# A change to a kernel

A Trainium2 kernel in Tile for eight cores. Each change is traced through the code before it is run; then its result is given, and at the end why.

## The inputs

From the reference program:

~~~python
kernel_name = 'mk_seq_preln_d1_jaxref_r4_d5dede'
_drawn_inputs = setup_float32
def setup_float32(seed: int=0):
    np.random.seed(seed)
    _w = jnp.asarray
    def _L0_attn_setup():
        import math
        import jax, jax.numpy as jnp
        import numpy as np
        D_MODEL = 256
        N_HEADS = 16
        HEAD_DIM = D_MODEL // N_HEADS
        B, L = (1, 1024)
        def _slopes(n_heads):
            ratio = 2.0 ** (-8.0 / n_heads)
            return jnp.asarray([ratio ** (i + 1) for i in range(n_heads)], dtype=jnp.float32)
        key = jax.random.key(0)
        ks = jax.random.split(key, 5)
        scale = 1.0 / math.sqrt(D_MODEL)
        return {'x': jax.random.normal(ks[0], (B, L, D_MODEL), dtype=jnp.float32), 'q_w': jax.random.normal(ks[1], (D_MODEL, D_MODEL), dtype=jnp.float32) * scale, 'k_w': jax.random.normal(ks[2], (D_MODEL, D_MODEL), dtype=jnp.float32) * scale, 'v_w': jax.random.normal(ks[3], (D_MODEL, D_MODEL), dtype=jnp.float32) * scale, 'o_w': jax.random.normal(ks[4], (D_MODEL, D_MODEL), dtype=jnp.float32) * scale}
    _L0_attn_in = _L0_attn_setup()
    def _L0_ffn_setup():
        import jax, jax.numpy as jnp
        import numpy as np
        B, S, D, F, E = (8, 256, 256, 1024, 8)
        EPS = 1e-05
        key = jax.random.key(0)
        ks = jax.random.split(key, 4)
        s = 0.02
        return {'input_features': jax.random.normal(ks[0], (B, S, D), jnp.float32), 'centroids': jax.random.normal(ks[1], (E, D), jnp.float32) * 0.1, 'ln_g': jnp.ones((E, D), jnp.float32), 'ln_b': jnp.zeros((E, D), jnp.float32), 'w1': jax.random.normal(ks[2], (E, D, F), jnp.float32) * s, 'b1': jnp.zeros((E, F), jnp.float32), 'w2': jax.random.normal(ks[3], (E, F, D), jnp.float32) * s, 'b2': jnp.zeros((E, D), jnp.float32)}
    _L0_ffn_in = _L0_ffn_setup()
    _d = {'L0_attn_x': _L0_attn_in['x'], 'L0_attn_q_w': _L0_attn_in['q_w'], 'L0_attn_k_w': _L0_attn_in['k_w'], 'L0_attn_v_w': _L0_attn_in['v_w'], 'L0_attn_o_w': _L0_attn_in['o_w'], 'L0_ffn_centroids': _L0_ffn_in['centroids'], 'L0_ffn_ln_g': _L0_ffn_in['ln_g'], 'L0_ffn_ln_b': _L0_ffn_in['ln_b'], 'L0_ffn_w1': _L0_ffn_in['w1'], 'L0_ffn_b1': _L0_ffn_in['b1'], 'L0_ffn_w2': _L0_ffn_in['w2'], 'L0_ffn_b2': _L0_ffn_in['b2']}
    _x0 = _d['L0_attn_x']
    _d['L0_attn_x'] = jax.random.normal(jax.random.fold_in(jax.random.key(0), 1), (4, 1024, 256), dtype=_x0.dtype)
    del _x0
    return _d
def setup_float32(seed=0):
    import zlib
    import numpy as np
    out = dict(_drawn_inputs(seed))
    spreads = {'L0_ffn_ln_g': (1.0, 0.6),
     'L0_ffn_ln_b': (0.0, 0.8),
     'L0_ffn_b1': (0.0, 0.41),
     'L0_ffn_b2': (0.0, 0.1)}
    factors = {}
    for name, (base, spread) in spreads.items():
        noise = np.random.default_rng([zlib.crc32(name.encode()), seed]).standard_normal(out[name].shape)
        drawn = base * np.exp(spread * noise) if base else spread * noise
        out[name] = jnp.asarray(drawn.astype(out[name].dtype))
    for name, factor in factors.items():
        out[name] = (out[name] * factor).astype(out[name].dtype)
    return out
def setup_inputs():
    return {k: jnp.asarray(v).astype(jnp.bfloat16) for k, v in setup_float32(0).items()}
~~~

## The kernel

This version passes the check below. Parts that the changes do not touch are left out, as marked.

~~~python
import numpy as np
import ml_dtypes
import concourse.bass as bass
import concourse.tile as tile
from concourse import mybir
BF = mybir.dt.bfloat16
F32 = mybir.dt.float32
I16 = mybir.dt.int16
U32 = mybir.dt.uint32
A = mybir.ActivationFunctionType
# ... lines 11 to 19 stand in the diff
    return np.asarray(a, dtype=np.float32).astype(ml_dtypes.bfloat16)
def _const_tables():
# ... lines 22 to 28 stand in the diff
        kaux[32 * i + 16] = (k // 128) * 128
        kaux[32 * i + 17] = (k // 128) * 128
        kaux[32 * i + 18] = k % 128
# ... lines 32 to 34 left out
    qtab = np.zeros((2, 1024), np.float32)
    qtab[0, 0:512] = 1.0
    qtab[1, 0:512] = 2 * np.arange(512) + 64
    for h in range(NH):
        s = np.float32(4.0 * ratio ** (h + 1))
        hi = np.float32(_bf(s))
        lo = np.float32(_bf(s - hi))
        r = 512 + 32 * h
        qtab[0, r + 16 : r + 20] = [hi, lo, hi, lo]
        qtab[1, r + 20] = -s
    main = np.concatenate([ident, upper, ones, base], axis=1)
# ... lines 46 to 52 stand in the diff
    return _bf(main), _bf(kaux), _bf(qtab), _bf(mask), iota, _bf(lim)
def kernel(tc, ins, outs):
    nc = tc.nc
    V, S, T, G = nc.vector, nc.scalar, nc.tensor, nc.gpsimd
    x = ins["L0_attn_x"]
# ... lines 58 to 68 left out
    with (
        tc.tile_pool(name="cst", bufs=1) as cp,
        tc.tile_pool(name="wk", bufs=2) as wp,
        tc.tile_pool(name="ps", bufs=2, space=bass.MemoryType.PSUM) as pp,
    ):
# ... lines 74 to 77 left out
        xt = cp.tile([128, 8, 256], BF, name="xt")
# ... lines 79 to 91 left out
        nc.scalar.dma_start(wqn[:], ins["L0_attn_q_w"].rearrange("(a p) n -> p a n", p=128))
        nc.sync.dma_start(xt[:, 4:8], xr[:, 4:8])
        nc.sync.dma_start(qtab[0:2], qtab_d[:, :])
        nc.sync.dma_start(wv[:], ins["L0_attn_v_w"].rearrange("(a p) n -> p a n", p=128))
# ... lines 96 to 100 left out
        nc.sync.dma_start(ow[:], ins["L0_attn_o_w"].rearrange("(a p) n -> p a n", p=128))
        cent = cp.tile([8, 256], BF, name="cent")
        nc.sync.dma_start(cent[:], ins["L0_ffn_centroids"][:, :])
        gb = cp.tile([8, 2, 256], BF, name="gb")
        nc.sync.dma_start(gb[:, 0], ins["L0_ffn_ln_g"][:, :])
# ... lines 106 to 122 stand in the diff
        base2 = cm[:, 384:400]
        eps = cp.tile([128, 1], F32, name="eps")
        G.memset(eps[:], EPS)
        eps2 = cp.tile([128, 1], F32, name="eps2")
        G.memset(eps2[:], EPS * EPS)
# ... lines 128 to 141 left out
        gbT = cp.tile([128, 2, 2, 8], BF, name="gbT")
        gbF = cp.tile([128, 2, 2, 8], F32, name="gbF")
        b1T = cp.tile([128, 8, 8], F32, name="b1T")
# ... lines 145 to 151 stand in the diff
        pdi = [0]
        def next_pd():
            pdi[0] += 1
            return pds[(pdi[0] - 1) % NPD]
        MAKE = {
            "m": lambda: pm()[:],
# ... lines 158 to 165 stand in the diff
            pass
        ops = []
        def op(alts, fn, deps=(), reads=(), alloc=(), rel=0, mode="F", warm=True, boost=0, cols=None):
            o = Op()
            o.cols = (alts["PE"] * 1.9 if cols is None else cols) if "PE" in alts else 0
            o.alts, o.fn, o.alloc, o.rel, o.mode, o.warm, o.boost = alts, fn, alloc, rel, mode, warm, boost
            o.reads = [(r if isinstance(r, tuple) else (r, 0)) for r in reads if r is not None]
            o.deps = list(dict.fromkeys([d for d in deps if d is not None] + [r[0] for r in o.reads]))
            o.nuse = [0] * len(alloc)
            o.succ = []
            for p, i in o.reads:
                p.nuse[i] += 1
            for d in o.deps:
                d.succ.append(o)
            o.idx = len(ops)
            o.done = False
            ops.append(o)
            return o
        def cpy(e, dst, src):
            if e is S:
                S.copy(dst, src)
            else:
                e.tensor_copy(dst, src)
        def bank(t):
            return t if len(t.shape) == 2 else t[:, 0]
        ANY = ("m", "s")
        def f_pad(w, wn):
            def f(e, t):
                e.tensor_copy(w[:, :, :, 0:16], wn[:].rearrange("p a (h r) -> p a h r", r=16))
# ... lines 195 to 204 left out
        for q in range(4):
            mv = cp.tile([128, 2, 2], F32, name=f"mv{q}")
# ... lines 207 to 226 left out
            def f_tr(e, t, q=q):
                pt = bank(t[0]).bitcast(BF)[:, 0:512].rearrange("p (a n t) -> p a n t", a=2, n=2)
# ... lines 229 to 285 left out
        def f_ct(e, t):
            pt = bank(t[0]).bitcast(BF)
# ... lines 288 to 292 left out
        def f_cte(e, t):
            pt = bank(t[0]).bitcast(BF)
# ... lines 295 to 298 left out
        def f_ow(e, t):
            pt = bank(t[0]).bitcast(BF).rearrange("p (a n t) -> p a n t", a=2, n=4)
# ... lines 301 to 321 left out
        def f_xo(e, t):
            pt = bank(t[0]).bitcast(BF).rearrange("p (a n t) -> p a n t", a=2, n=4)
# ... lines 324 to 326 left out
        def f_xoe(e, t):
            cpy(e, xoT[:].rearrange("p a (n t) -> p a n t", n=4), bank(t[0]).bitcast(BF).rearrange("p (a n t) -> p a n t", a=2, n=4))
        c1 = op({"DVE": 540}, f_c1, rel=11000)
# ... lines 330 to 332 left out
        ct = op({"PE": 450}, f_ct, deps=[c4], alloc=(ANY,), mode="X", cols=0)
        cte = op({"DVE": 380}, f_cte, reads=[ct])
        owt = op({"PE": 280}, f_ow, alloc=(ANY,), rel=11000, cols=0)
        owe = op({"DVE": 331, "ACT": 478}, f_owe, reads=[owt])
        oc = op({"PE": 220}, f_oc, deps=[owe, cte], alloc=(ANY,), cols=64)
        oce = op({"DVE": 300}, f_oce, reads=[oc])
        ro = op({"DVE": 202, "POOL": 600}, f_ro, rel=11000)
        rx = op({"POOL": 930}, f_rx, rel=6000)
        rx2 = op({"DVE": 75}, f_rx2, deps=[rx, cte])
        xot = op({"PE": 540}, f_xo, alloc=(ANY,), rel=11000, cols=0)
        xoe = op({"DVE": 598, "ACT": 904}, f_xoe, reads=[xot])
# ... lines 344 to 350 stand in the diff
        f_oT = {}
        norms = {}
        for qc in range(4):
            j0 = 128 * qc
            for g in range(4):
                blocks = list(range(2 * qc))
                wl = [(True, blocks[:2])]
                if blocks[2:]:
                    wl.append((False, blocks[2:]))
# ... lines 360 to 389 left out
                def f_pv(e, t, parts=(), g=g, first=True):
# ... lines 391 to 394 left out
                    for n, (ex, fin, diag, i, pieces) in enumerate(parts):
# ... lines 396 to 398 left out
                        for hh in range(2):
                            for kb, c0 in reversed(todo):
                                T.matmul(av[:, 2 * i + hh], lhsT=t[1 + n][:, hh, c0 : c0 + 128], rhs=va[:, kb, 4 * g + 2 * i + hh], start=False, stop=False, skip_group_check=True)
# ... lines 402 to 404 left out
                for parts in cuts:
# ... lines 406 to 408 left out
                    if pv is None:
                        MBP = ("m",) if len(cuts) == 1 else ("s",)
                        pv = op({"PE": 40 + 25 * nmm}, fn, deps=dd, reads=[(p[0], 0) for p in parts], alloc=(MBP,), cols=68 + 17 * nmm)
                        last_pv = pv
                    else:
# ... lines 414 to 420 stand in the diff
                if g % 2:
                    a = g // 2
                    def f_ot(e, t, qc=qc, a=a):
                        T.transpose(bank(t[0]).bitcast(BF)[:, 0:128], onb[qc][:].rearrange("p h r -> p (h r)")[:, 128 * a : 128 * a + 128], ident)
                    def f_ote(e, t, qc=qc, a=a):
                        cpy(e, oTs[qc][:, a], bank(t[0]).bitcast(BF)[:, 0:128])
                    f_oT[qc, a] = (f_ot, f_ote)
# ... lines 428 to 466 stand in the diff
                    for a in range(2):
                        T.matmul(x1[:, 0:264], lhsT=xoT[:, a, js], rhs=rX[:, a], start=a == 0, stop=False, skip_group_check=True)
                        T.matmul(x1[:, 256:264], lhsT=xoT[:, a, js], rhs=cT[:, 1, a], start=False, stop=False, skip_group_check=True)
                def f_xl(e, t, qc=qc):
                    x1 = bank(t[0])
                    js = slice(128 * qc, 128 * qc + 128)
                    for a in range(2):
                        T.matmul(x1[:, 0:264], lhsT=oTs[qc][:, a], rhs=rO[:, a], start=a == 0, stop=False, skip_group_check=True)
                        T.matmul(x1[:, 256:264], lhsT=oTs[qc][:, a], rhs=ocl[:, a], start=False, stop=False, skip_group_check=True)
                    for a in range(2):
                        for i in range(2):
                            T.matmul(x1[:, 256:264], lhsT=xoT[:, a, js], rhs=cT[:, i, a], start=False, stop=(a, i) == (1, 1), skip_group_check=True)
                def f_xadd(e, t, qc=qc):
                    V.tensor_tensor(x1s[qc][:, 0:256], bank(t[0])[:, 0:256], xo[:, qc], OP.add)
# ... lines 481 to 502 left out
                def f_chb(e, t, c=c, mx=mx, ix=ix, oh=oh, qc=qc, mv=mv, st2=st2):
# ... lines 504 to 507 left out
                    V.bn_aggr(mv[:, c], st2[:])
                    V.tensor_scalar(oh[:, c], iota[:, 0:8], ix[:, c, 0:1], None, OP.is_equal)
                if qc < 3:
                    o_oh[c] = op({"DVE": 600}, f_ch, reads=xsrc, deps=[xl], boost=500)
                else:
                    o_oh[c] = op({"DVE": 760}, f_chb, reads=xsrc, deps=[xl], boost=500)
                def f_bst(e, t, c=c, mv=mv, st2=st2, qc=qc):
                    V.bn_stats(st2[:], x1s[qc][:, 0:256])
                    V.bn_aggr(mv[:, c], st2[:])
                bst = op({"DVE": 540}, f_bst, deps=[xe]) if qc < 3 else o_oh[c]
                def f_rr(e, t, c=c, mv=mv, rr=rr):
                    S.activation(rr[:, 1, c : c + 1], mv[:, c, 1:2], A.Ln, bias=eps2[:], scale=1.0 + EPS)
                    S.activation(rr[:, 1, c : c + 1], rr[:, 1, c : c + 1], A.Exp, scale=-0.5)
                def f_rr1(e, t, c=c, mv=mv, rr=rr):
                    S.activation(rr[:, 0, c : c + 1], mv[:, c, 1:2], A.Ln, bias=eps[:])
# ... lines 523 to 553 stand in the diff
                    V.tensor_scalar_add(mr[:, c, 1:2], r1, 1.0)
                    V.tensor_scalar(bs[:, c], x1s[qc][:, 0:256], mr[:, c, 1:2], mr[:, c, 0:1], OP.mult, OP.subtract)
                def f_a1(e, t, c=c, al=al, mx=mx, rr=rr):
                    V.tensor_tensor(al[:, c : c + 1], mx[:, c, 0:1], rr[:, 0, c : c + 1], OP.mult)
                def f_a2(e, t, c=c, al=al):
                    S.activation(al[:, c : c + 1], al[:, c : c + 1], A.Exp, scale=-1.0)
                def f_a3(e, t, c=c, al=al):
                    V.tensor_scalar(al[:, c : c + 1], al[:, c : c + 1], 1e30, 1.0, OP.min, OP.add)
                    V.reciprocal(al[:, c : c + 1], al[:, c : c + 1])
                sg["tok", c] = (f_xl, f_xadd, f_ch, f_bst, f_rr, f_rr1, f_rk, f_sl, f_x2n, f_bs, f_a1, f_a2, f_a3)
                sg["pt", c] = (f_pt, f_pte)
                o_bs[c] = op({"DVE": 600}, f_bs, deps=[orr, xe])
                a1 = op({"DVE": 71}, f_a1, deps=[orr, o_oh[c]])
                a2 = op({"ACT": 95}, f_a2, deps=[a1])
                o_al[c] = op({"DVE": 290}, f_a3, deps=[a2])
# ... lines 569 to 664 stand in the diff
            pr = xt[:, 1:5].rearrange("p a d -> p (a d)")
            prT = xn[:, 0:4].rearrange("p a d -> p (a d)").rearrange("p (b j) -> p b j", j=128)
            for h in range(NH):
                g, i = h // 4, h % 4
                rows = slice(32 * i, 32 * i + 32)
                for n0 in range(0, nk, 512):
                    n1 = min(n0 + 512, nk)
                    T.matmul(sc[:, n0:n1], lhsT=QT[rows, g, 128 * qc : 128 * qc + 128], rhs=KT[rows, g, n0:n1], start=True, stop=True)
                V.tensor_tensor(sc[:, nk - 256 : nk], sc[:, nk - 256 : nk], xt[:, 0], OP.min)
                V.reduce_max(flm[:, 0:1], sc[:, 0:nk], axis=AX.X)
                V.tensor_scalar_mul(flm[:, 1:2], flm[:, 0:1], -0.25)
                S.activation(pr[:, 0:nk], sc[:, 0:nk], A.Exp, bias=flm[:, 1:2], scale=0.25)
                pt = ps[:, 0].bitcast(BF).rearrange("p (b j) -> p b j", j=128)
                for b in range(nk // 128):
                    T.transpose(pt[:, b], pr[:, 128 * b : 128 * b + 128], ident)
                V.tensor_copy(prT[:, 0 : nk // 128], pt[:, 0 : nk // 128])
                av = ps[:, 1, 0:17]
                for b in range(nk // 128):
                    T.matmul(av, lhsT=prT[:, b], rhs=va[:, b, h], start=b == 0, stop=b == nk // 128 - 1)
                V.reciprocal(flm[:, 2:3], av[:, 16:17])
                V.tensor_scalar(onb[qc][:, h], av[:, 0:16], flm[:, 2:3], None, OP.mult)
            for a in range(2):
# ... lines 687 to 753 stand in the diff
                        f_xadd(V, bk)
                        f_ch(V, bk)
                        f_bst(V, ())
                        f_rr(S, ())
                        f_rr1(S, ())
                        f_rk(T, [ps[:, 0]])
                        f_sl(V, [ps[:, 0]])
                        f_x2n(V, ())
                        f_bs(V, ())
# ... lines 763 to 770 stand in the diff
        TICK, TICK0, ENTRY = 3413.3, 1519.0, 3060
        for o in reversed(ops):
            o.bl = min(o.alts.values()) + o.boost + max([p.bl + LAT for p in o.succ], default=0)
        class Rec:
            pass
        def build(slack, alpha, actbias, extra, target, noise, seed):
            rng = np.random.default_rng(seed)
            prio = {o: o.bl + noise * rng.standard_normal() for o in ops}
            free = {"PE": 1100, "ACT": 1400, "DVE": 2300, "POOL": 2000}
            mode = "F"
            hist = {r: [] for r in RINGS}
            R = {}
            ticks = {}
            schedule = []
# ... lines 785 to 811 left out
            while avail:
# ... lines 813 to 828 left out
                tmin, _, eng, dmin = min((b[1], -prio[o], b[2], b[3]) for b, o in cands)
                lim = tmin + max(slack, alpha * dmin)
                pick = max([(prio[o], -b[1], -o.idx, b, o) for b, o in cands if b[2] == eng and b[1] <= lim], key=lambda z: z[:3])
                b, o = pick[3], pick[4]
                _, start, e, d, rings = b
                r = Rec()
                r.nd = 0
                if e == "PE":
# ... lines 837 to 842 left out
                    mode = o.mode
# ... lines 844 to 875 left out
            if len(schedule) < len(ops):
                return None
            return max(R[o].finish for o in ops), schedule, R
# ... lines 879 to 883 left out
        _, schedule, R = bestrun
        for o in ops:
            o.eng, o.names, o.nd, o.start, o.finish = R[o].eng, R[o].names, R[o].nd, R[o].start, R[o].finish
        def emit(o):
            o.tiles = [MAKE[r]() for r in o.names]
            for _ in range(o.nd):
                T.matmul(bank(o.tiles[0])[:, 0:272], lhsT=zer[:, 0:128], rhs=zer[:], start=True, stop=True)
# ... lines 891 to 902 stand in the diff
~~~

## The check

Each version is built for the chip and then run in the instruction-level simulator with its race detector on. The run must end, and the outputs must be finite and agree with the reference within bounds. A version can fail by a data race, a semaphore race, a deadlock, NaN or inf, wrong values, a read of memory that it has not written, or a refusal by the build. The simulator fills memory that was never written with NaN and refuses most reads of bytes that still belong to an earlier tile. Tile gives a tile its slot at its first write; tiles of one tag take their slots in the order in which the code first writes them, while other ready work may be reordered; a deadlock over slots is found when the kernel is built.

## Change 1, to the kernel above

~~~diff
--- before.py
+++ after.py
@@ -11,9 +11,8 @@
 OP = mybir.AluOpType
 AX = mybir.AxisListType
 EPS = 1e-5
-SEGS = ((0, 2), (2, 4))
 NH = 16
-CAP = 64
+SEGS = (((0, 1), 64), ((2,), 32), ((3,), 32))
 def input_shard_spec():
     return {"L0_attn_x": (("core_a", "core_b"), None, None)}
 def _bf(a):
@@ -22,7 +21,8 @@
     ident = np.eye(128, dtype=np.float32)
     upper = np.triu(np.ones((128, 128), np.float32), 1)
     ones = np.ones((128, 128), np.float32)
-    base = np.tile(np.arange(8, dtype=np.float32) * (CAP / 128.0), (128, 2))
+    e8 = np.arange(8, dtype=np.float32)
+    base = np.tile(np.concatenate([e8 * (64 / 128.0), e8 * (32 / 128.0)]), (128, 1))
     kaux = np.zeros((128, 1024), np.float32)
     k = np.arange(1024)
     for i in range(4):
@@ -46,7 +46,7 @@
     kl = np.arange(128)[:, None]
     jj = np.arange(64)[None, :]
     mask = np.stack([(kl <= 2 * jj + c).astype(np.float32) for c in range(2)])
-    iota = np.tile(np.arange(8 * CAP, dtype=np.int16), (128, 1))
+    iota = np.tile(np.arange(512, dtype=np.int16), (128, 1))
     kk = np.arange(256)[None, :]
     jq = np.arange(128)[:, None]
     lim = np.stack([np.where(kk <= 2 * jq + c, 3e38, -3e38) for c in range(2)])
@@ -106,17 +106,21 @@
         nc.sync.dma_start(gb[:, 1], ins["L0_ffn_ln_b"][:, :])
         b1n = cp.tile([64, 128], BF, name="b1n")
         nc.sync.dma_start(b1n[:], ins["L0_ffn_b1"].rearrange("e (a p) -> (e a) p", p=128))
-        iota = cp.tile([128, 8 * CAP], I16, name="iota")
+        iota = cp.tile([128, 512], I16, name="iota")
         nc.sync.dma_start(iota[:], iota_d[:, :])
         b2r = cp.tile([128, 4, 256], BF, name="b2r")
         for hf in range(2):
             src = ins["L0_ffn_b2"].rearrange("(s h) d -> h s d", h=2)[hf : hf + 1]
             nc.sync.dma_start(b2r[64 * hf : 64 * hf + 64], src.broadcast_to([64, 4, 256]))
+        b2q = cp.tile([128, 2, 256], BF, name="b2q")
         w1 = cp.tile([128, 8, 2, 1024], BF, name="w1")
         w2 = cp.tile([128, 8, 8, 256], BF, name="w2")
         for e in range(0, 8, 2):
             nc.sync.dma_start(w1[:, e : e + 2], ins["L0_ffn_w1"][e : e + 2].rearrange("e (a p) f -> p e a f", p=128))
             nc.sync.dma_start(w2[:, e : e + 2], ins["L0_ffn_w2"][e : e + 2].rearrange("e (a p) d -> p e a d", p=128))
+        for q in range(4):
+            src = ins["L0_ffn_b2"].rearrange("(s h) d -> h s d", h=4)[q : q + 1]
+            nc.sync.dma_start(b2q[32 * q : 32 * q + 32], src.broadcast_to([32, 2, 256]))
         ident = cm[:, 0:128]
         upper = cm[:, 128:256]
         ones = cm[:, 256:384]
@@ -145,7 +149,6 @@
         rO = cp.tile([128, 2, 264], BF, name="rO")
         rX = cp.tile([128, 2, 264], BF, name="rX")
         ocl = cp.tile([128, 2, 8], BF, name="ocl")
-        NS = 8 * CAP // 128
         NPF = 6
         ENG = {"PE": T, "ACT": S, "DVE": V, "POOL": G}
         RINGS = {"m": 2, "s": 3, "pd": NPD, "pf": NPF, "h": 6, "xgt": 2}
@@ -158,8 +161,8 @@
             "s": lambda: pb()[:],
             "pd": next_pd,
             "pf": lambda: wp.tile([128, 2, 512], BF, name="pf", bufs=NPF),
-            "h": lambda: wp.tile([128, 8, CAP], BF, name="hb", bufs=RINGS["h"]),
-            "xgt": lambda: wp.tile([128, 8, CAP], BF, name="xgt", bufs=2),
+            "h": lambda: wp.tile([128, 512], BF, name="hb", bufs=RINGS["h"]),
+            "xgt": lambda: wp.tile([128, 512], BF, name="xgt", bufs=2),
         }
         TRIALS = [(60, 0.0, ab, ex, 3200, nz, sd) for sd in range(8) for ab in (0, 150) for ex in (0, 1) for nz in (0, 300, 600)]
         class Op:
@@ -344,7 +347,7 @@
         tables = [oce, ro, rx2, xoe]
         onb = [cp.tile([128, 16, 16], BF, name=f"on{qc}") for qc in range(4)]
         oTs = [cp.tile([128, 2, 128], BF, name=f"oT{qc}") for qc in range(4)]
-        recs = [cp.tile([128, 2, 16], F32, name=f"rec{k}") for k in range(2)]
+        recs = [cp.tile([128, 16], F32, name=f"rec{qc}") for qc in range(4)]
         x1s = [cp.tile([128, 264], F32, name=f"x1_{qc}") for qc in range(4)]
         last_exp = None
         otr_ev = {}
@@ -414,7 +417,7 @@
                         last_pv = op({"PE": 25 * nmm}, fn, deps=dd + [last_pv], reads=[(pv, 0)] + [(p[0], 0) for p in parts], cols=17 * nmm)
                 def f_n(e, t, qc=qc, g=g):
                     av = bank(t[0])[:, 0:68].rearrange("p (h r) -> p h r", r=17)
-                    rec = recs[qc // 2][:, qc % 2, 4 * g : 4 * g + 4]
+                    rec = recs[qc][:, 4 * g : 4 * g + 4]
                     V.reciprocal(rec, av[:, :, 16])
                     V.tensor_tensor(onb[qc][:, 4 * g : 4 * g + 4], av[:, :, 0:16], rec.unsqueeze(2).broadcast_to([128, 4, 16]), OP.mult)
                 norms[qc, g] = op({"DVE": 360}, f_n, reads=[pv], deps=[last_pv])
@@ -428,39 +431,43 @@
                     ot = op({"PE": 70}, f_ot, deps=[norms[qc, g - 1], norms[qc, g]], alloc=((ANY if qc == 3 else ("m",)),), cols=0)
                     otr_ev[qc, a] = op({"DVE": 131, "ACT": 160}, f_ote, reads=[ot])
         obs, obx, flvs = {}, {}, {}
-        fin_ops = {0: [], 1: []}
-        flag_ops = {}
-        flags = {}
+        fin_ops = {}
         segs = {}
         last_s1 = None
         f3 = None
-        for k in range(2):
-            MB = ("m",) if k == 0 else ANY
-            mx = cp.tile([128, 2, 8], F32, name=f"mx{k}")
-            ix = cp.tile([128, 2, 8], U32, name=f"ix{k}")
-            oh = cp.tile([128, 2, 8], BF, name=f"oh{k}")
-            mv = cp.tile([128, 2, 2], F32, name=f"mvx{k}")
-            rr = cp.tile([128, 2, 2], F32, name=f"rr{k}")
-            slot = cp.tile([128, 2], F32, name=f"slot{k}")
-            sl = cp.tile([128, 2, 8], F32, name=f"sl{k}")
-            perm = cp.tile([128, 2, 8 * CAP], BF, name=f"perm{k}")
-            xn2 = cp.tile([128, 2, 256], BF, name=f"xn2{k}")
-            bs = cp.tile([128, 2, 256], F32, name=f"bs{k}")
-            al = cp.tile([128, 2], F32, name=f"al{k}")
-            mr = cp.tile([128, 2, 2], F32, name=f"mr{k}")
-            pT = cp.tile([128, NS, 2, 128], BF, name=f"pT{k}")
-            xg = cp.tile([128, 2, 8, CAP], BF, name=f"xg{k}")
+        NSEG = len(SEGS)
+        for k, (qcs, cap) in enumerate(SEGS):
+            nq = len(qcs)
+            NS = 8 * cap // 128
+            final = k == NSEG - 1
+            fin_ops[k] = []
+            MB = ANY if final else ("m",)
+            mx = cp.tile([128, nq, 8], F32, name=f"mx{k}")
+            ix = cp.tile([128, nq, 8], U32, name=f"ix{k}")
+            oh = cp.tile([128, nq, 8], BF, name=f"oh{k}")
+            mv = cp.tile([128, nq, 2], F32, name=f"mvx{k}")
+            rr = cp.tile([128, 2, nq], F32, name=f"rr{k}")
+            slot = cp.tile([128, nq], F32, name=f"slot{k}")
+            sl = cp.tile([128, nq, 8], F32, name=f"sl{k}")
+            perm = cp.tile([128, nq, 8 * cap], BF, name=f"perm{k}")
+            xn2 = cp.tile([128, nq, 256], BF, name=f"xn2{k}")
+            bs = cp.tile([128, nq, 256], F32, name=f"bs{k}")
+            al = cp.tile([128, nq], F32, name=f"al{k}")
+            mr = cp.tile([128, nq, 2], F32, name=f"mr{k}")
+            pT = cp.tile([128, NS, nq, 128], BF, name=f"pT{k}")
+            xg = cp.tile([128, 2, 8, cap], BF, name=f"xg{k}")
             ysb = cp.tile([128, NS, 256], BF, name=f"ysb{k}")
-            obx[k] = cp.tile([128, 512 + 2 * k], BF, name=f"ob{k}")
-            ob = obx[k][:, 0:512].rearrange("p (c d) -> p c d", c=2)
-            fl = cp.tile([128, 40], BF, name=f"fl{k}")
+            b2t = b2r if cap == 64 else b2q
+            obx[k] = cp.tile([128, 256 * nq + 2 * final], BF, name=f"ob{k}")
+            ob = obx[k][:, 0 : 256 * nq].rearrange("p (c d) -> p c d", d=256)
+            if final:
+                G.memset(obx[k][:, 256 * nq : 256 * nq + 2], 0.0)
+            fl = cp.tile([128, 16 * nq + 8], BF, name=f"fl{k}")
             flv = cp.tile([128, 1], F32, name=f"flv{k}")
             flvs[k] = flv
-            obs[k] = ob
-            sg = segs[k] = dict(oh=oh, slot=slot, ix=ix, perm=perm, xg=xg, bs=bs, al=al, ysb=ysb, ob=ob)
+            sg = segs[k] = dict(slot=slot, ix=ix, perm=perm, xg=xg, bs=bs, al=al, ob=ob)
             o_oh, o_perm, o_xn2, o_pT, o_bs, o_al = {}, {}, {}, {}, {}, {}
-            for c in range(2):
-                qc = 2 * k + c
+            for c, qc in enumerate(qcs):
                 def f_x1(e, t, qc=qc):
                     x1 = bank(t[0])
                     js = slice(128 * qc, 128 * qc + 128)
@@ -523,31 +530,31 @@
                     S.activation(rr[:, 0, c : c + 1], rr[:, 0, c : c + 1], A.Exp, scale=-0.5)
                 orr0 = op({"ACT": 430}, f_rr, deps=[bst])
                 orr = op({"ACT": 430}, f_rr1, deps=[bst])
-                def f_rk(e, t, c=c, oh=oh):
+                def f_rk(e, t, c=c, oh=oh, cap=cap):
                     pr = bank(t[0])
-                    T.matmul(pr[:, 0:8], lhsT=ones, rhs=base2[:, 0:8], start=True, stop=False, skip_group_check=True)
+                    T.matmul(pr[:, 0:8], lhsT=ones, rhs=base2[:, 0:8] if cap == 64 else base2[:, 8:16], start=True, stop=False, skip_group_check=True)
                     if c:
                         T.matmul(pr[:, 0:8], lhsT=ones, rhs=oh[:, 0], start=False, stop=False, skip_group_check=True)
                     T.matmul(pr[:, 0:8], lhsT=upper, rhs=oh[:, c], start=False, stop=True, skip_group_check=True)
                 def f_sl(e, t, c=c, oh=oh, sl=sl, slot=slot):
                     V.tensor_tensor(sl[:, c], bank(t[0])[:, 0:8], oh[:, c], OP.mult)
                     V.reduce_sum(slot[:, c : c + 1], sl[:, c], axis=AX.X)
-                def f_pm(e, t, c=c, perm=perm, slot=slot):
-                    V.tensor_scalar(perm[:, c], iota[:], slot[:, c : c + 1], None, OP.is_equal)
+                def f_pm(e, t, c=c, perm=perm, slot=slot, cap=cap):
+                    V.tensor_scalar(perm[:, c], iota[:, 0 : 8 * cap], slot[:, c : c + 1], None, OP.is_equal)
                 def f_x2n(e, t, c=c, xn2=xn2, mv=mv, rr=rr, qc=qc):
                     V.tensor_scalar(xn2[:, c], x1s[qc][:, 0:256], mv[:, c, 0:1], rr[:, 1, c : c + 1], OP.subtract, OP.mult)
                 rk = op({"PE": 80}, f_rk, deps=[o_oh[c], o_oh.get(0)], alloc=(MB,), cols=24)
                 slo = op({"DVE": 310}, f_sl, reads=[rk])
-                o_perm[c] = op({"DVE": 263}, f_pm, deps=[slo])
+                o_perm[c] = op({"DVE": 263 if cap == 64 else 195}, f_pm, deps=[slo])
                 o_xn2[c] = op({"DVE": 323}, f_x2n, deps=[orr0, xe])
-                def f_pt(e, t, c=c, perm=perm):
-                    pt = bank(t[0]).bitcast(BF)[:, 0:512].rearrange("p (s t) -> p s t", s=NS)
+                def f_pt(e, t, c=c, perm=perm, NS=NS):
+                    pt = bank(t[0]).bitcast(BF)[:, 0 : 128 * NS].rearrange("p (s t) -> p s t", s=NS)
                     for i in range(NS):
                         T.transpose(pt[:, i], perm[:, c, 128 * i : 128 * i + 128], ident)
-                def f_pte(e, t, c=c, pT=pT):
-                    cpy(e, pT[:, :, c], bank(t[0]).bitcast(BF)[:, 0:512].rearrange("p (s t) -> p s t", s=NS))
-                ptt = op({"PE": 280}, f_pt, deps=[o_perm[c]], alloc=(MB,), cols=0)
-                o_pT[c] = op({"DVE": 331, "ACT": 478}, f_pte, reads=[ptt])
+                def f_pte(e, t, c=c, pT=pT, NS=NS):
+                    cpy(e, pT[:, :, c], bank(t[0]).bitcast(BF)[:, 0 : 128 * NS].rearrange("p (s t) -> p s t", s=NS))
+                ptt = op({"PE": 70 * NS}, f_pt, deps=[o_perm[c]], alloc=(MB,), cols=0)
+                o_pT[c] = op({"DVE": 331, "ACT": 478} if NS == 4 else {"DVE": 200, "ACT": 265}, f_pte, reads=[ptt])
                 def f_bs(e, t, c=c, mr=mr, mv=mv, rr=rr, bs=bs, qc=qc):
                     r1 = rr[:, 0, c : c + 1]
                     V.tensor_tensor(mr[:, c, 0:1], mv[:, c, 0:1], r1, OP.mult)
@@ -569,96 +576,110 @@
             xg_ops = {}
             gops = []
             for d in range(2):
-                def f_g(e, t, d=d, xn2=xn2, perm=perm):
-                    for c in range(2):
-                        T.matmul(bank(t[0]), lhsT=xn2[:, c, 128 * d : 128 * d + 128], rhs=perm[:, c], start=c == 0, stop=c == 1)
+                def f_g(e, t, d=d, xn2=xn2, perm=perm, nq=nq, cap=cap):
+                    for c in range(nq):
+                        T.matmul(bank(t[0])[:, 0 : 8 * cap], lhsT=xn2[:, c, 128 * d : 128 * d + 128], rhs=perm[:, c], start=c == 0, stop=c == nq - 1)
                 sg["g", d] = f_g
-                go = op({"PE": 530}, f_g, deps=[o_xn2[0], o_xn2[1], o_perm[0], o_perm[1]], alloc=(MB,))
+                go = op({"PE": 530 if cap == 64 else 140}, f_g, deps=list(o_xn2.values()) + list(o_perm.values()), alloc=(MB,))
                 gops.append(go)
-                if k == 0:
-                    def f_gm(e, t, d=d):
-                        V.tensor_tensor(t[0][:], bank(t[1]).rearrange("p (e t) -> p e t", e=8), gbT[:, 0, d].unsqueeze(2).broadcast_to([128, 8, CAP]), OP.mult)
-                    def f_ga(e, t, d=d, xg=xg):
-                        e.tensor_tensor(xg[:, d], t[0][:], gbT[:, 1, d].unsqueeze(2).broadcast_to([128, 8, CAP]), OP.add)
-                    gm = op({"DVE": 602}, f_gm, reads=[go], deps=[cte], alloc=(("xgt",),))
-                    ga = op({"POOL": 1000, "DVE": 602}, f_ga, reads=[gm])
+                if not final:
+                    def f_gm(e, t, d=d, cap=cap):
+                        V.tensor_tensor(t[0][:, 0 : 8 * cap].rearrange("p (e t) -> p e t", e=8), bank(t[1])[:, 0 : 8 * cap].rearrange("p (e t) -> p e t", e=8), gbT[:, 0, d].unsqueeze(2).broadcast_to([128, 8, cap]), OP.mult)
+                    def f_ga(e, t, d=d, xg=xg, cap=cap):
+                        e.tensor_tensor(xg[:, d], t[0][:, 0 : 8 * cap].rearrange("p (e t) -> p e t", e=8), gbT[:, 1, d].unsqueeze(2).broadcast_to([128, 8, cap]), OP.add)
+                    gm = op({"DVE": 602 if cap == 64 else 335}, f_gm, reads=[go], deps=[cte], alloc=(("xgt",),))
+                    ga = op({"POOL": 1000, "DVE": 602} if cap == 64 else {"POOL": 625, "DVE": 335}, f_ga, reads=[gm])
                     for e_ in range(8):
                         xg_ops[d, e_] = ga
-            if k == 1:
+            if final:
                 for e_ in range(8):
                     for d in range(2):
-                        def f_ge(e, t, d=d, xg=xg, e_=e_):
-                            src = bank(t[0]).rearrange("p (e t) -> p e t", e=8)[:, e_]
+                        def f_ge(e, t, d=d, xg=xg, e_=e_, cap=cap):
+                            src = bank(t[0])[:, cap * e_ : cap * e_ + cap]
                             if e is S:
                                 S.activation(xg[:, d, e_], src, A.Identity, bias=gbF[:, 1, d, e_ : e_ + 1], scale=gbF[:, 0, d, e_ : e_ + 1])
                             else:
                                 V.tensor_scalar(xg[:, d, e_], src, gbF[:, 0, d, e_ : e_ + 1], gbF[:, 1, d, e_ : e_ + 1], OP.mult, OP.add)
-                        xg_ops[d, e_] = op({"DVE": 252, "ACT": 200}, f_ge, reads=[gops[d]], deps=[cte])
-            hr_ops = {}
+                        xg_ops[d, e_] = op({"DVE": 220, "ACT": 180}, f_ge, reads=[gops[d]], deps=[cte])
+            u_ops = []
             y_ops = []
-            for e_ in range(8):
-                def f_s1(e, t, e_=e_, xg=xg):
-                    phv = bank(t[0]).rearrange("p (a t) -> p a t", a=8)
-                    for a in range(8):
-                        for d in range(2):
-                            T.matmul(phv[:, a], lhsT=w1[:, e_, d, 128 * a : 128 * a + 128], rhs=xg[:, d, e_], start=d == 0, stop=d == 1)
-                def f_hb(e, t, e_=e_):
-                    V.tensor_tensor(t[1][:], bank(t[0]).rearrange("p (a t) -> p a t", a=8), b1T[:, e_].unsqueeze(2).broadcast_to([128, 8, CAP]), OP.add)
+            ne = 64 // cap
+            for u in range(8 // ne):
+                es = [ne * u + q for q in range(ne)]
+                def f_s1(e, t, es=es, xg=xg, cap=cap):
+                    for q, e_ in enumerate(es):
+                        for a in range(8):
+                            c0 = (8 * q + a) * cap
+                            for d in range(2):
+                                T.matmul(bank(t[0])[:, c0 : c0 + cap], lhsT=w1[:, e_, d, 128 * a : 128 * a + 128], rhs=xg[:, d, e_], start=d == 0, stop=d == 1)
+                def f_hb(e, t, es=es, cap=cap):
+                    b1v = b1T[:, es[0] : es[-1] + 1].rearrange("p e a -> p (e a)")
+                    n = 8 * len(es)
+                    V.tensor_tensor(t[1][:].rearrange("p (a t) -> p a t", a=n), bank(t[0]).rearrange("p (a t) -> p a t", a=n), b1v.unsqueeze(2).broadcast_to([128, n, cap]), OP.add)
                 def f_hr(e, t):
                     if e is S:
                         S.activation(t[0][:], t[0][:], A.Relu)
                     else:
                         V.tensor_scalar_max(t[0][:], t[0][:], 0.0)
-                sg["s1", e_] = (f_s1, f_hb, f_hr)
-                s1 = op({"PE": 540}, f_s1, deps=[xg_ops[0, e_], xg_ops[1, e_], last_s1], alloc=(MB, ("h",)), rel=14000 + 6200 * (e_ // 2))
+                sg["s1", u] = (f_s1, f_hb, f_hr)
+                s1 = op({"PE": 540 if cap == 64 else 810}, f_s1, deps=[xg_ops[d, e_] for d in range(2) for e_ in es] + [last_s1], alloc=(MB, ("h",)), rel=14000 + 6200 * (es[0] // 2), cols=1024)
                 last_s1 = s1
                 hb = op({"DVE": 602}, f_hb, reads=[(s1, 0), (s1, 1)])
                 hr = op({"DVE": 202, "ACT": 520}, f_hr, deps=[hb], reads=[(s1, 1)])
-                hr_ops[e_] = (s1, hr)
-                if e_ % 2:
-                    i = e_ // 2
-                    def f_s2(e, t, i=i, half=0):
+                u_ops.append((s1, hr))
+                if u % 2:
+                    i = u // 2
+                    def f_s2(e, t, i=i, half=0, cap=cap):
                         py = bank(t[0])
+                        per = 128 // cap
                         for a in range(4 * half, 4 * half + 4):
-                            for q in range(2):
-                                T.matmul(py[64 * q : 64 * q + 64, 0:256], lhsT=t[1 + q][:, a], rhs=w2[:, 2 * i + q, a], start=a == 0, stop=a == 7)
-                    hbs = [(hr_ops[e_ - 1][0], 1), (hr_ops[e_][0], 1)]
-                    hrs = [hr_ops[e_ - 1][1], hr_ops[e_][1]]
-                    sa = op({"PE": 540}, lambda e, t, f=f_s2: f(e, t, half=0), reads=hbs, deps=hrs, alloc=(MB,), rel=18000 + 6200 * i, mode="C", cols=2048)
+                            for q in range(per):
+                                c0 = (8 * (q % (per // 2)) + a) * cap
+                                T.matmul(py[cap * q : cap * q + cap, 0:256], lhsT=t[1 + q // (per // 2)][:, c0 : c0 + cap], rhs=w2[:, per * i + q, a], start=a == 0, stop=a == 7)
+                    hbs = [(u_ops[u - 1][0], 1), (u_ops[u][0], 1)]
+                    hrs = [u_ops[u - 1][1], u_ops[u][1]]
+                    sa = op({"PE": 540}, lambda e, t, f=f_s2: f(e, t, half=0), reads=hbs, deps=hrs, alloc=(MB,), rel=18000 + 6200 * (i * 64 // cap + 64 // cap - 1), mode="C", cols=2048)
                     sb = op({"PE": 540}, lambda e, t, f=f_s2: f(e, t, half=1), reads=[sa] + hbs, deps=hrs, mode="C", cols=2048)
-                    def f_y(e, t, i=i, ysb=ysb):
-                        V.tensor_tensor(ysb[:, i], bank(t[0])[:, 0:256], b2r[:, i], OP.add)
+                    def f_y(e, t, i=i, ysb=ysb, b2t=b2t):
+                        V.tensor_tensor(ysb[:, i], bank(t[0])[:, 0:256], b2t[:, i], OP.add)
                     sg["s2", i] = (f_s2, f_y)
                     y_ops.append(op({"DVE": 335}, f_y, reads=[sa], deps=[sb]))
-            for c in range(2):
-                def f_f(e, t, c=c, pT=pT, ysb=ysb, lo=0, hi=NS):
+            for c in range(nq):
+                def f_f(e, t, c=c, pT=pT, ysb=ysb, lo=0, hi=NS, NS=NS):
                     for i in range(lo, hi):
                         T.matmul(bank(t[0])[:, 0:256], lhsT=pT[:, i, c], rhs=ysb[:, i], start=i == 0, stop=i == NS - 1)
                 def f_o(e, t, c=c, al=al, bs=bs, ob=ob):
                     V.scalar_tensor_tensor(ob[:, c], bank(t[0])[:, 0:256], al[:, c : c + 1], bs[:, c], OP.mult, OP.add)
                 sg["f", c] = f_f
-                if k == 0:
-                    fo = op({"PE": 540}, f_f, deps=y_ops + [o_pT[c]], alloc=(MB,))
+                if not final:
+                    fo = op({"PE": 135 * NS}, f_f, deps=y_ops + [o_pT[c]], alloc=(MB,))
                     foe = fo
                 else:
-                    fo = op({"PE": 400}, lambda e, t, f=f_f: f(e, t, hi=NS - 1), deps=y_ops[:-1] + [o_pT[c]], alloc=(MB,))
-                    foe = op({"PE": 135}, lambda e, t, f=f_f: f(e, t, lo=NS - 1), deps=[y_ops[-1]], reads=[fo])
+                    fo = op({"PE": 135 * NS - 135}, lambda e, t, f=f_f, hi=NS - 1: f(e, t, hi=hi), deps=y_ops[:-1] + [o_pT[c]], alloc=(MB,))
+                    foe = op({"PE": 135}, lambda e, t, f=f_f, lo=NS - 1: f(e, t, lo=lo), deps=[y_ops[-1]], reads=[fo])
                 fin_ops[k].append(op({"DVE": 396}, f_o, reads=[fo], deps=[foe, o_bs[c], o_al[c]]))
-            def f_fl(e, t, k=k, fl=fl, oh=oh):
-                rc = recs[k][:].rearrange("p c h -> p (c h)")
-                V.tensor_scalar(fl[:, 0:32], rc, 2.0**-80, -64.0, OP.is_ge, OP.mult)
-                V.scalar_tensor_tensor(fl[:, 0:32], rc, 2.0**100, fl[:, 0:32], OP.is_le, OP.mult)
-                V.tensor_scalar_add(fl[:, 0:32], fl[:, 0:32], 64.5)
-                V.tensor_tensor(fl[:, 32:40], oh[:, 0], oh[:, 1], OP.add)
-            def f_fm(e, t, fl=fl):
-                T.matmul(bank(t[0])[:, 0:40], lhsT=ones, rhs=fl[:], start=True, stop=True)
-            def f_fg(e, t, k=k, flv=flv):
-                V.reduce_max(flv[:], bank(t[0])[:, 0:40], axis=AX.X)
-                if k:
-                    V.tensor_scalar(obx[1][:, 512:514], flv[:].broadcast_to([128, 2]), flvs[0][:, 0:1], CAP + 0.25, OP.max, OP.is_gt)
-            f1 = op({"DVE": 290}, f_fl, deps=[o_oh[0], o_oh[1]] + [norms[2 * k + c, g] for c in range(2) for g in range(4)])
+            def f_fl(e, t, qcs=qcs, fl=fl, oh=oh):
+                n = 16 * len(qcs)
+                for c, qc in enumerate(qcs):
+                    V.tensor_scalar(fl[:, 16 * c : 16 * c + 16], recs[qc][:], 2.0**-80, -1024.0, OP.is_ge, OP.mult)
+                    V.scalar_tensor_tensor(fl[:, 16 * c : 16 * c + 16], recs[qc][:], 2.0**100, fl[:, 16 * c : 16 * c + 16], OP.is_le, OP.mult)
+                V.tensor_scalar_add(fl[:, 0:n], fl[:, 0:n], 1024.0)
+                if len(qcs) == 2:
+                    V.tensor_tensor(fl[:, n : n + 8], oh[:, 0], oh[:, 1], OP.add)
+                else:
+                    V.tensor_copy(fl[:, n : n + 8], oh[:, 0])
+            def f_fm(e, t, fl=fl, nq=nq):
+                T.matmul(bank(t[0])[:, 0 : 16 * nq + 8], lhsT=ones, rhs=fl[:], start=True, stop=True)
+            def f_fg(e, t, k=k, flv=flv, nq=nq, cap=cap, final=final):
+                V.reduce_max(flv[:], bank(t[0])[:, 0 : 16 * nq + 8], axis=AX.X)
+                if k == 0:
+                    V.tensor_scalar_mul(flv[:], flv[:], 1.0 / cap)
+                else:
+                    dst = obx[k][:, 256 * nq : 256 * nq + 1] if final else flv[:]
+                    V.scalar_tensor_tensor(dst, flv[:], 1.0 / cap, flvs[k - 1][:], OP.mult, OP.max)
+            f1 = op({"DVE": 130 + 140 * nq}, f_fl, deps=list(o_oh.values()) + [norms[qc, g] for qc in qcs for g in range(4)])
             f2 = op({"PE": 40}, f_fm, deps=[f1], alloc=(MB,), cols=40)
-            f3 = op({"DVE": 75 + 75 * k}, f_fg, reads=[f2], deps=[f3])
+            f3 = op({"DVE": 150}, f_fg, reads=[f2], deps=[f3])
         def slow_attention(ps, qc):
             nk = 256 * (qc + 1)
             sc = ps.rearrange("p b n -> p (b n)")
@@ -687,67 +708,75 @@
                 f_ot, f_ote = f_oT[qc, a]
                 f_ot(T, [ps[:, 0]])
                 f_ote(V, [ps[:, 0]])
-        def slow_experts(ps, k):
+        def slow_experts(ps, k, passes):
+            qcs, cap = SEGS[k]
+            nq, ne = len(qcs), 64 // cap
             sg = segs[k]
             slot, perm, xg, bs, al = sg["slot"], sg["perm"], sg["xg"], sg["bs"], sg["al"]
             b0, b1 = ps[:, 0], ps[:, 1]
-            hbuf = [xt[:, 1 + 2 * q : 3 + 2 * q].rearrange("p a d -> p (a d)").rearrange("p (a t) -> p a t", t=CAP) for q in range(2)]
-            rank, inr, sp = flm[:, 4:6], flm[:, 6:8], flm[:, 8:10]
+            hbuf = [xt[:, 1 + 2 * q : 3 + 2 * q].rearrange("p a d -> p (a d)") for q in range(2)]
+            rank, inr, sp = (flm[:, 4 + 2 * z : 4 + 2 * z + nq] for z in range(3))
             V.tensor_copy(rank, sg["ix"][:, :, 0])
-            V.scalar_tensor_tensor(rank, rank, -float(CAP), slot[:], OP.mult, OP.add)
-            for p in range(256 // CAP):
-                lo = p * CAP
+            V.scalar_tensor_tensor(rank, rank, -float(cap), slot[:], OP.mult, OP.add)
+            for p in passes:
+                lo = p * cap
                 V.tensor_scalar(inr, rank, lo - 0.5, None, OP.is_ge)
-                V.scalar_tensor_tensor(inr, rank, lo + CAP - 0.5, inr, OP.is_le, OP.mult)
+                V.scalar_tensor_tensor(inr, rank, lo + cap - 0.5, inr, OP.is_le, OP.mult)
                 V.tensor_scalar_add(sp, slot[:], 1.0 - lo)
                 V.tensor_tensor(sp, sp, inr, OP.mult)
                 V.tensor_scalar_add(sp, sp, -1.0)
-                for c in range(2):
-                    V.tensor_scalar(perm[:, c], iota[:], sp[:, c : c + 1], None, OP.is_equal)
+                for c in range(nq):
+                    V.tensor_scalar(perm[:, c], iota[:, 0 : 8 * cap], sp[:, c : c + 1], None, OP.is_equal)
                     f_pt, f_pte = sg["pt", c]
                     f_pt(T, [b0])
                     f_pte(V, [b0])
                 for d in range(2):
                     sg["g", d](T, [b0])
                     for e_ in range(8):
-                        V.tensor_scalar(xg[:, d, e_], b0[:, CAP * e_ : CAP * e_ + CAP], gbF[:, 0, d, e_ : e_ + 1], gbF[:, 1, d, e_ : e_ + 1], OP.mult, OP.add)
-                for e_ in range(8):
-                    f_s1, f_hb, f_hr = sg["s1", e_]
-                    h = hbuf[e_ % 2]
+                        V.tensor_scalar(xg[:, d, e_], b0[:, cap * e_ : cap * e_ + cap], gbF[:, 0, d, e_ : e_ + 1], gbF[:, 1, d, e_ : e_ + 1], OP.mult, OP.add)
+                for u in range(8 // ne):
+                    f_s1, f_hb, f_hr = sg["s1", u]
+                    h = hbuf[u % 2]
                     f_s1(T, [b0, h])
                     f_hb(V, [b0, h])
                     f_hr(V, [h])
-                    if e_ % 2:
-                        f_s2, f_y = sg["s2", e_ // 2]
+                    if u % 2:
+                        f_s2, f_y = sg["s2", u // 2]
                         f_s2(T, [b1] + hbuf, half=0)
                         f_s2(T, [b1] + hbuf, half=1)
                         f_y(V, [b1])
-                for c in range(2):
+                for c in range(nq):
                     sg["f", c](T, [b1])
                     V.scalar_tensor_tensor(bs[:, c], b1[:, 0:256], al[:, c : c + 1], bs[:, c], OP.mult, OP.add)
             V.tensor_copy(sg["ob"], bs[:])
         flm = cp.tile([128, 16], F32, name="flm")
-        evs = [cp.tile([128, 8, 512 + 2 * k], BF, name=f"ev{k}") for k in range(2)]
+        fli = cp.tile([128, 3], mybir.dt.int32, name="fli")
+        evs = [cp.tile([128, 8, obx[k].shape[1]], BF, name=f"ev{k}") for k in range(NSEG)]
         def send(k):
             ev = evs[k]
+            qcs = SEGS[k][0]
+            nq = len(qcs)
             with tc.collective(replica_groups=[list(range(8))], shared_outs=[ev[:]], sems=1) as ccx:
                 (recv,) = ccx.sems
                 ccx.remote_dma_broadcast_einops(ev[:], obx[k][:], remote_sem=recv, repeat="R p f -> S p R f")
                 ccx.wait_inc(recv, 16, acquire=[ev[:]])
             dst = out.rearrange("b (n p c) d -> b c p n d", p=128, c=2)
             for r in range(8):
-                (nc.sync if r % 2 == 0 or k == 0 else nc.scalar).dma_start(dst[r // 2, r % 2, :, 2 * k : 2 * k + 2], ev[:, r, 0:512].rearrange("p (n d) -> p n d", n=2))
+                (nc.scalar if r % 2 and k == NSEG - 1 else nc.sync).dma_start(dst[r // 2, r % 2, :, qcs[0] : qcs[0] + nq], ev[:, r, 0 : 256 * nq].rearrange("p (n d) -> p n d", n=nq))
         def recompute():
             ps = pb()[:]
             nc.sync.dma_start(xt[:, 0], lim_d[bass.ds(par_s, 1)].rearrange("c p j -> p (c j)"))
-            flag = cp.tile([128, 1], mybir.dt.int32, name="flag")
-            V.reduce_max(flag[:], evs[1][:, :, 512], axis=AX.X)
-            rv = nc.values_load(flag[0:1, 0:1], min_val=0, max_val=1)
-            with tc.If(rv > 0):
-                for k in range(2):
-                    for c in range(2):
-                        slow_attention(ps, 2 * k + c)
-                    for c in range(2):
+            fmax = flm[:, 12:13]
+            V.reduce_max(fmax, evs[-1][:, :, 256], axis=AX.X)
+            for z, lim in enumerate((1.0, 2.0, 8.0)):
+                V.tensor_scalar(fli[:, z : z + 1], fmax, lim, None, OP.is_gt)
+            redo, more, range_ = (nc.values_load(fli[0:1, z : z + 1], min_val=0, max_val=1) for z in range(3))
+            with tc.If(redo > 0):
+                with tc.If(range_ > 0):
+                    for qc in range(4):
+                        slow_attention(ps, qc)
+                for k, (qcs, _) in enumerate(SEGS):
+                    for c in range(len(qcs)):
                         f_xl, f_xadd, f_ch, f_bst, f_rr, f_rr1, f_rk, f_sl, f_x2n, f_bs, f_a1, f_a2, f_a3 = segs[k]["tok", c]
                         bk = [ps[:, 1]]
                         f_xl(T, bk)
@@ -763,8 +792,11 @@
                         f_a1(V, ())
                         f_a2(S, ())
                         f_a3(V, ())
-                    slow_experts(ps, k)
-                for k in range(2):
+                    slow_experts(ps, k, (0, 1))
+                with tc.If(more > 0):
+                    for k in range(NSEG):
+                        slow_experts(ps, k, (2, 3))
+                for k in range(NSEG):
                     send(k)
         LAT = 185
         SAME = {"PE": 0, "DVE": 130, "ACT": 145, "POOL": 130}
@@ -891,12 +923,12 @@
             o.fn(ENG[o.eng], o.tiles + [p.tiles[i] for p, i in o.reads])
         ET = mybir.EngineType
         last_pool = max(i for i, o in enumerate(schedule) if o.eng == "POOL")
-        last_a = max(max(schedule.index(o) for o in fin_ops[0]), last_pool)
+        pos = {k: max([last_pool] + [schedule.index(o) for o in fin_ops[k]]) for k in range(NSEG - 1)}
         with tc.manual_schedule(engines={ET.PE, ET.Activation, ET.DVE, ET.Pool}):
-            for o in schedule[: last_a + 1]:
+            for i, o in enumerate(schedule):
                 emit(o)
-            send(0)
-            for o in schedule[last_a + 1 :]:
-                emit(o)
-        send(1)
+                for k in pos:
+                    if pos[k] == i:
+                        send(k)
+        send(NSEG - 1)
         recompute()
~~~

### Trace

1. The hunks, in order.
 - Constants: `SEGS` becomes three segments, `((0,1),64)`, `((2,),32)`, `((3,),32)`. `CAP` goes away.
 - `base`: columns 0-7 hold e*0.5 and columns 8-15 hold e*0.25. `iota` keeps 512 entries.
 - New tile `b2q` [128,2,256], with four DMAs of 32 partitions each.
 - Tags `h` and `xgt` become flat [128,512]. `recs` becomes four [128,16] tiles.
 - The segment loop is parametrised by `nq`, `cap`, `NS` and `final`. `rr` is [128,2,nq]. `obx` gets 2 extra columns only on the final segment, zeroed by `G.memset`.
 - Rank, perm, gather, s1, s2, combine and flag ops take the new shapes.
 - Fallback: `slow_experts` takes passes; nested `tc.If` blocks; `fli` has three flags.
 - `send` covers three segments, with positions in `pos`.

2. Are names of the removed constants still used? `CAP` was used in `base`, `iota`, `h`, `xgt`, the tiles `perm` and `xg`, `f_gm`, `f_ga`, `f_hb`, `hbuf`, `slow_experts` and `f_fg`, and all of these are rewritten. `NS = 8 * CAP // 128` is removed and redefined per segment. `obs` is still initialised but no longer filled; its only printed reader was the old loop. The left-out lines cannot be checked for `CAP`.

3. Do closures capture the right segment? `f_pt`, `f_pte`, `f_f`, `f_g`, `f_s1`, `f_s2`, `f_fl` and `f_fg` bind what they use of `NS`, `cap`, `nq`, `qcs` by default; `f_y` binds `b2t`. `f_pm` binds `cap`; `f_rk` binds `cap` and `oh`. `f_hb` binds `es, cap`. `f_rr1` keeps `rr=rr`, and `rr[:, 0, c:c+1]` fits [128,2,nq]. In `f_o`, all are bound. Closed.

4. Rank arithmetic. `ones` summed over 128 rows of e*0.25 gives 32e, and e*0.5 gives 64e. Both are exact in bf16. With c=0 the rank matmuls are base then `upper`; segment 0 c=1 adds `oh[:,0]`. Slot is 32e plus rank; `iota[:, 0:256]` compares at cap 32. An overflow rank of 32 or more lands in the next expert's slot, so two tokens may share a slot; this must raise the flag.

5. Gather at cap 32: lhsT `xn2[:,0,128d:+128]`, rhs `perm[:,0]` of 256 columns, output `bank[:,0:256]`, start and stop both True with nq=1. `f_gm` reads 256 columns as [128,8,32] and writes `t[0][:,0:256]`. `f_ga` reads the same 256. The final segment reads `bank(t[0])[:, 32e:32e+32]`. All columns read were written.

6. s1 at cap 32: ne=2, u in 0..3, es=[2u,2u+1]. c0 = (8q+a)*32: q=0,a=0 gives 0; q=1,a=7 gives 480..512. All 512 columns are filled, one fp32 bank. Each start clears bits for the whole bank, but the pair d=0,d=1 of one column block runs back to back, so no open group is lost. `f_hb`: `b1T[:, 2u:2u+2]` viewed "p e a -> p (e a)" is contiguous, n=16, and `t` is viewed [128,16,32]: column (8q+a)*32. This matches. At cap 64, n=8 and the view is [128,8,64], as before.

7. s2 at cap 32: u=1 gives i=0, u=3 gives i=1. per=4, q=0..3, expert 4i+q. t[1+q//2] selects unit 2i+q//2, whose experts are 4i and 4i+1 for q//2=0. c0 = (8*(q%2)+a)*32, so q=3, a=7 gives 480. Output partitions 32q..32q+32. The output start partitions 0, 32, 64, 96 are the column tiles the Trainium skill's TensorE page allows for M=32. The four groups are interleaved over a within one bank, with start at a==0. Does one group's start clear another's bits? The PSUM page makes the zero region bank times written quadrant, and each q has its own quadrant, so no. All share one row tile, since K=128. At cap 64, per=2, q//1=q, c0=(8*0+a)*64: as before.

8. `f_y`: slot row 32q in group i holds expert 4i+q. `b2q[32q:]` is filled from "(s h) d -> h s d" with h=4, so s=i, h=q: expert 4i+q. The slice [1,2,256] is broadcast to [32,2,256]. This matches the destination shape. Its DMA is traced before any reader.

9. Combine: `pT[:, i, c]` comes from `perm[:, c, 128i:]`, NS=2; `f_pt` writes 256 bf16 columns. For the final segment, hi=1 and lo=1: fo runs i=0 with start, foe i=1 with stop. The lambdas bind `hi` and `lo`, so NS cannot drift.

10. `ob` view: `obx[k][:, 0:256*nq].rearrange("p (c d) -> p c d", d=256)`. Final obx is [128,258]. `G.memset` of 256:258 happens before the manual schedule; `f_fg` later writes column 256. Column 257 stays 0 and is initialised for the broadcast.

11. Flags. `fl` holds 16*nq+8 columns. An in-range rec gives: is_ge yields 1*-1024, is_le 1 times it = -1024, plus 1024 = 0. Out of range gives 1024. The ones-matmul sums 128 partitions, so any bad row gives at least 1024. Counts are at most 256, so count/64 is at most 4 and count/32 at most 4; 1024/64 = 16 > 8. NaN rec compares false and yields 1024, also flagged. Thresholds: over 1 means overflow, over 2 means passes 2 and 3, and over 8 means range. Two passes at cap 64 cover 128 and at cap 32 cover 64, so ratio 2 is right; four passes cover 256 and 128. Is the bf16 flag precise near 1? 33/32 = 1.03125 is exact in bf16, as is 65/64 (7 fraction bits). 129/64 = 2.015625 also is exact. Closed. `f3` is chained by `deps=[f3]`, so `flvs[k-1]` is ready; it is scaled at k=0 and a maximum at k=1. `f_fg`'s in-place flv uses [128,1] operands; a [P,1] scalar is legal.

12. Is column 256 written before the final send? In the final segment, `f3` writes it, and send(2) comes after every op. Old code relied on the same position. For k=0 and k=1, obx has no flag column, and `pos[k]` takes the maximum over `fin_ops[k]` and `last_pool`. If both positions equal `last_pool`, both sends are made at that index, in key order, and every POOL op precedes them. `send` is called inside `manual_schedule`, as before, now twice; evs are separate tiles with one semaphore each.

13. `send` DMAs: destination `qcs[0]:qcs[0]+nq` with [128,nq,256], source `ev[:, r, 0:256*nq]` reshaped with n=nq. All four chunks are covered: 0-1, 2, 3.

14. Flag read: `evs[-1][:, :, 256]` gives [128,8] max; the eight cores agree. `fli` is int32 from is_gt, 0 or 1. Three values are loaded from `fli[0:1, z:z+1]`. Nested `tc.If` holds no collective of its own; sends sit in the outer one, whose condition is the same on all cores. Inside `slow_experts`, `rank` is `flm[:,4:4+nq]`, at offsets 4, 6, 8; `fmax` is column 12, apart from columns 0-2.

15. Does the fallback fire with stale inputs? `f_sl` and the `tok` functions are rerun. `slow_experts` passes (2,3) accumulate on `bs`, which still holds the first passes. `hbuf` is [128,512], matching `f_hb`'s flat view. `f_s2` receives `[b1]+hbuf`. `f_bst` uses `mv` of the segment. When range is not hit, the fast `oTs` stay valid.

16. Space: `b2q` adds 1 KiB. Per-partition perm drops from 4 KiB to 3 KiB, pT from 4 KiB to 2+2*0.5=3 KiB, xg from 4 to 4 KiB, ysb 4 to 4 KiB; evs were 8*(512+514)*2 = 16416 B and become 8*(512+256+258)*2 = 16416 B. Growth is negligible.

17. Slot order: the greedy scheduler allocates rings by op. Are rings still released? The `h` ring has 6; each s2 holds two units as before. Segment order is preserved by `last_s1`. `build` returns None if a trial sticks; the allocation rules are left out. PSUM mode `"m"` applies to segments 0 and 1, `ANY` to the last, with the same needs per op. A third segment adds work, not a new kind of hold.

18. The riskiest access is the four interleaved 32-row groups in one bank, closed by the quadrant-wise zero region and outputs `py[cap * q : cap * q + cap]`. The next is the extra collective, closed by its own `ev` and semaphore. No fault follows from the printed lines; the residual doubt is in the left-out scheduler and the nested branches. The forecast is a pass.

Verdict before the run: it passes the check (chance of passing: 77 in 100).

### Result

The version passed the check.

## Why change 1 passed

A near version read memory that it had not written, or went out of bounds:

~~~text
concourse.bass_interp.WorkerFailure: Worker process crashed during simulation: 1 (exit code 1), 2 (exit code 1), 3 (exit code 1), 4 (exit code 1), 5 (exit code 1), 6 (exit code 1), 8 (exit code 1)
Worker 1 raised RuntimeError: Attempt to read data for sbuf tensor ob2_277 (id: 133) accessed memory that's partially uninitialized
(The other workers' errors are in this exception's `raised`, and on stderr.)
~~~

From that version to this one:

~~~diff
--- before.py
+++ after.py
@@ -461,4 +461,6 @@
             obx[k] = cp.tile([128, 256 * nq + 2 * final], BF, name=f"ob{k}")
             ob = obx[k][:, 0 : 256 * nq].rearrange("p (c d) -> p c d", d=256)
+            if final:
+                G.memset(obx[k][:, 256 * nq : 256 * nq + 2], 0.0)
             fl = cp.tile([128, 16 * nq + 8], BF, name=f"fl{k}")
             flv = cp.tile([128, 1], F32, name=f"flv{k}")
~~~

The final segment's `obx[k]` is allocated `256 * nq + 2 * final` wide, 258 columns at `nq` = 1. `f_o` writes columns 0 to 255 through `ob`. `f_fg` writes only column 256, by `dst = obx[k][:, 256 * nq : 256 * nq + 1] if final else flv[:]`. Column 257 has no arithmetic writer, yet `send` pushes the whole tile: `ccx.remote_dma_broadcast_einops(ev[:], obx[k][:], ...)`.

The line that keeps this right is `G.memset(obx[k][:, 256 * nq : 256 * nq + 2], 0.0)`, issued when the tile is created. `f_fg` later overwrites column 256, and column 257 stays zero. The near version differs by that memset and its `if final:` alone. Its message names `ob2_277`, the tile `name=f"ob{k}"` gives for k = 2, and calls the memory "partially uninitialized". That fits one unwritten column; the reader is not named, and is likely the broadcast.

The rule comes from the check: a version can fail by a read of memory that it has not written. The kernel before the change needed no memset, because its `f_fg` wrote both extra columns, `obx[1][:, 512:514]`, from `flv[:].broadcast_to([128, 2])`. Segments 0 and 1 have no extra columns. Of the two extra columns the fallback's test reads only column 256, `evs[-1][:, :, 256]`, and the output DMAs read neither, so the values are unaffected by column 257.

On a chip. No chip run of this version is shown, and a pass in the simulator leaves that open.

The trace in hindsight. The forecast was right. Step 10 decided it: it found that `f_fg` writes one of two extra columns and that the memset leaves 257 initialised for the broadcast. The last step nevertheless called the 32-row matmul groups the riskiest access.

Step 11 does not follow at "Counts are at most 256, so count/64 is at most 4 and count/32 at most 4": from 256 the bound on count/32 would be 8. The stated bound holds because a `nq` = 1 segment has only 128 tokens and 128/32 = 4, which leaves the conclusion standing.

Step 17 rested on left-out allocation lines; the result settles that the build finds no slot deadlock. Step 2's doubt over `CAP` in left-out lines is settled too, since the kernel builds. Step 2 is wrong to call the old loop a reader of `obs`: the printed loop only wrote it, by `obs[k] = ob`, which changes nothing. Whether the run took the fallback arms is not shown.

To carry over. When a flag write is narrowed while its tile keeps its padded width and is still sent whole, list every column the send reads and name the writer of each, including padding nobody uses.
